# A change to a kernel

A Trainium2 kernel in raw Bass. Each change is traced through the code before it is run; then its result is given, and at the end why.

## The inputs

The reference program's inputs, by name, type and shape:

~~~text
x: float32 [128, 64, 128]
ctx_1024: float32 [128, 64, 128]
mask_BxSxS2_ik1: int32 [128, 64, 64]
L0_attn_Wq: float32 [128, 128]
L0_attn_Wk: float32 [128, 128]
L0_attn_Wv: float32 [128, 128]
L0_attn_Wo: float32 [128, 128]
L0_attn_norm_const: float32 [1, 16, 1, 1]
L0_xattn_Wq: float32 [128, 128]
L0_xattn_bq: float32 [128]
L0_xattn_Wk: float32 [128, 128]
L0_xattn_bk: float32 [128]
L0_xattn_Wv: float32 [128, 128]
L0_xattn_bv: float32 [128]
L0_xattn_Wo: float32 [128, 128]
L0_xattn_bo: float32 [128]
L0_ffn_w1: float32 [512, 128]
L0_ffn_conv_w: float32 [512, 1, 3]
L0_ffn_conv_b: float32 [512]
L0_ffn_w2: float32 [128, 512]
L1_attn_W_qkv: float32 [128, 384]
L1_attn_b_qkv: float32 [384]
L1_attn_A_qkv: float32 [128, 8]
L1_attn_B_qkv: float32 [8, 384]
L1_attn_W_proj: float32 [128, 128]
L1_attn_b_proj: float32 [128]
L1_attn_A_proj: float32 [128, 8]
L1_attn_B_proj: float32 [8, 128]
L1_xattn_Wq: float32 [16, 128, 8]
L1_xattn_Wk: float32 [16, 128, 8]
L1_xattn_Wv: float32 [16, 128, 8]
L1_xattn_Wu: float32 [128, 128]
L1_xattn_bu: float32 [128]
L1_ffn_router_w: float32 [128, 8]
L1_ffn_router_b: float32 [8]
L1_ffn_w1: float32 [8, 128, 1024]
L1_ffn_w2: float32 [8, 512, 128]
~~~

## The kernel

This version passes the check below. Parts that the changes do not touch are left out, as marked.

~~~python
from contextlib import ExitStack
from dataclasses import dataclass
import numpy as np
import concourse.bass as bass
from concourse import mybir
F32 = mybir.dt.float32
BF16 = mybir.dt.bfloat16
I32 = mybir.dt.int32
ALU = mybir.AluOpType
ACT = mybir.ActivationFunctionType
AX = mybir.AxisListType
P = 128
D = 128
S = 64
# ... lines 15 to 17 left out
QUARTER = P // 4
NPQ = NPAIR // 4
RING = 4
LEAD = 7
QROWS = NPQ * 2 * HD
VCOLS = 2 * (QROWS + HD)
F = 512
FC = F // P
X_FIRST = 8
CONV_BANK = 3
BSTEP = 32
BROWS = 2 * BSTEP + 1
E = 8
# ... lines 31 to 34 left out
C_ID, C_BLK, C_TRI, C_ONES, C_QM, C_KM, C_SEL, C_OZ, C_IOTA = 0, 128, 256, 384, 512, 514, 516, 772, 836
N_IOTA = 80
C_TOKEN = C_IOTA + N_IOTA
N_TILES = 64
C_N = C_TOKEN + N_TILES
R = D + 4
MEAN, RSTD, GATE, TOKEN = D, D + 1, D + 2, D + 3
REGION = N_TILES * P
FILL = 8
N_ROWS = E * REGION + FILL * P
GROUP = 8
XRING = 8
# ... lines 47 to 49 left out
def constants():
# ... lines 51 to 63 left out
        for h2 in range(2):
# ... lines 65 to 69 left out
class Core:
    def __init__(self, nc, nt):
        self.nc, self.nt, self.held = nc, nt, []
    def sem(self, name):
        self.held.append(self.nc.alloc_semaphore(name=name))
        return self.held[-1]
# ... lines 76 to 84 left out
def pipeline(eng, nt, lead, body, unroll=1):
# ... lines 86 to 93 left out
def pipeline_pairs(eng, nt, lead, body, unroll=4):
# ... lines 95 to 102 left out
def pipeline_ring(eng, nt, lead, body, ring=RING):
# ... lines 104 to 111 left out
def pipeline_groups(eng, nt, lead, first, trail, body, group=GROUP):
# ... lines 113 to 122 left out
class Raw:
    def __init__(self, nc, ctx):
        def sb(name, shape, dt=F32):
            return ctx.enter_context(nc.sbuf_tensor(name, shape, dt))
        self.lin = sb("w_raw_lin", [P, 4, D])
        self.cross = sb("w_raw_cross", [P, 4, D])
        self.w1n = sb("w1n", [P, FC, D])
        self.w2n = sb("w2n", [P, FC, P])
# ... lines 131 to 134 left out
        self.bv = sb("bv", [P, 2])
        self.conv_b = sb("conv_b", [BROWS, F])
        self.loaded = nc.alloc_semaphore(name="weights_loaded")
        self.count = 0
# ... lines 139 to 141 left out
def load_weights(nc, k, a, sp):
    raw = k.raw
    def one(c):
        return c.rearrange("(d one) -> d one", one=1)
    def row(c):
# ... lines 147 to 181 left out
def prepare_linear(nc, k, a):
    with ExitStack() as ctx:
        def sb(name, shape, dt=F32):
            return ctx.enter_context(nc.sbuf_tensor(name, shape, dt))
        raw = k.raw
        nconst = sb("nconst", [P, 2])
        sc = sb("sc_lin", [P, 1])
        pst = ctx.enter_context(nc.psum_tensor("pst_lin", [P, 512], F32))
        s = {n: k.sem("prep_lin_" + n) for n in ("const", "loaded", "nconst", "transposed", "sig", "vscale", "rows")}
        xv = a["x"].rearrange("(t b) s d -> (b s) t d", b=2)
        with nc.Block() as block:
            @block.sync
            def _(sp):
                for i, n in enumerate(("L0_attn_Wq", "L0_attn_Wk", "L0_attn_Wv", "L0_attn_Wo")):
                    sp.dma_start(raw.lin[:, i, :], a[n]).then_inc(s["loaded"], 16)
                sp.dma_start(k.x[:, 0:X_FIRST, :], xv[:, 0:X_FIRST, :]).then_inc(k.x_in, 16)
                sp.dma_start(k.x[:, X_FIRST:k.nt, :], xv[:, X_FIRST:k.nt, :]).then_inc(k.x_rest, 16)
            @block.scalar
            def _(act):
                act.dma_start(k.const[:, :], a["const"]).then_inc(s["const"], 16)
                with nc.allow_non_contiguous_dma(reason="one value for each head"):
                    act.dma_start(nconst[:, 0:1], a["L0_attn_norm_const"][0].rearrange("h a b -> h (a b)").unsqueeze(1)
                                  .broadcast_to([H, HD, 1])).then_inc(s["nconst"], 16)
                act.wait_ge(s["nconst"], 16)
                nc.scalar.activation(nconst[:, 1:2], nconst[:, 0:1], ACT.Sigmoid).then_inc(s["sig"], 1)
                act.wait_ge(s["sig"], 1)
                nc.scalar.activation(sc[:, 0:1], nconst[:, 1:2], ACT.Exp, scale=-float(np.log(S))).then_inc(s["vscale"], 1)
                act.wait_ge(s["transposed"], 1)
                nc.scalar.activation(k.w_lin[:, :], pst[:, 0:3 * P], ACT.Copy)
                nc.scalar.activation(k.w_lin_o[:, :], pst[:, 3 * P:4 * P], ACT.Copy)
            @block.tensor
            def _(pe):
                pe.wait_ge(s["const"], 16)
                pe.wait_ge(s["loaded"], 4 * 16)
                for i in range(4):
                    last = nc.tensor.transpose(pst[:, i * P:(i + 1) * P], raw.lin[:, i, :], k.const[:, C_ID:C_ID + P])
                last.then_inc(s["transposed"], 1)
            @block.vector
            def _(dve):
                nc.vector.memset(k.no_row[:, :, 0:TOKEN], 0.0)
                nc.vector.memset(k.no_row[:, :, TOKEN:R], NO_TOKEN).then_inc(s["rows"], 1)
                dve.wait_ge(s["const"], 16)
                nc.vector.tensor_copy(k.identb[:, :], k.const[:, C_ID:C_ID + P])
                dve.wait_ge(s["vscale"], 1)
                nc.vector.tensor_scalar(k.blk[:, :], k.const[:, C_BLK:C_BLK + P], sc[:, 0:1], None, ALU.mult)
def prepare(nc, k, a):
    with ExitStack() as ctx:
        def sb(name, shape, dt=F32):
            return ctx.enter_context(nc.sbuf_tensor(name, shape, dt))
        raw = k.raw
        wt = sb("w_scaled", [P, 2, F])
        wq = sb("w_tern", [P, 2, F], BF16)
        w1c = sb("w1_conv", [P, 3, FC, D])
        lora_at = sb("lora_at", [HD, 2, P])
        bvb = sb("bv_cols", [P, 2, P])
        part = [raw.conv_b] + [sb(f"bias_part{i}", [BROWS, F]) for i in range(2)]
# ... lines 238 to 247 stand in the diff
                act.wait_ge(s["lora_t"], 1)
                nc.scalar.activation(lora_at[:, :, :], pst[0:HD, 2, 0:2 * P].rearrange("p (a c) -> p a c", a=2),
                                     ACT.Copy).then_inc(s["lora_evac"], 1)
# ... lines 251 to 261 stand in the diff
                ident = k.const[:, C_ID:C_ID + P]
                for i in range(2):
                    last = nc.tensor.transpose(pst[0:HD, 2, i * P:(i + 1) * P], raw.lora_a[:, i, :], ident)
                last.then_inc(s["lora_t"], 1)
                for i in range(4):
                    last = nc.tensor.transpose(pst[:, 1, i * P:(i + 1) * P], raw.cross[:, i, :], ident)
                last.then_inc(s["transposed"], 1)
                pe.wait_ge(s["asum"], 1)
                nc.tensor.matmul(pst[:, 6, 0:2], k.const[:, C_ONES:C_ONES + P], asum[:, :], start=True, stop=True).then_inc(s["total"], 1)
                pe.wait_ge(s["lora_evac"], 1)
# ... lines 272 to 292 stand in the diff
                order = k.sem("prep_dve_order")
                def after(ins):
                    step[0] += 1
                    ins.then_inc(order, 1)
                    dve.wait_ge(order, step[0])
                dve.wait_ge(raw.loaded, raw.count)
# ... lines 299 to 334 stand in the diff
def layernorm_stats(nc, dve, k, n, ln):
    wait(dve, ln["rstd"], n)
    nc.vector.bn_stats(ln["st"][:, :], k.x[:, col(n), :].rearrange("p a d -> p (a d)")).then_inc(ln["stats"], 1)
def layernorm_var(nc, ln):
# ... lines 339 to 349 left out
def layernorm_memory(nc, k, ctx, tag):
# ... lines 351 to 353 left out
    for n in ("stats", "var", "vare", "rstd", "normed"):
        parts[n] = k.sem(f"{tag}_ln_{n}")
    return parts
def linear_attention(nc, k, a):
    with ExitStack() as ctx:
        def sb(name, shape, dt=F32):
            return ctx.enter_context(nc.sbuf_tensor("lin_" + name, shape, dt))
        def ps(name, w=512):
            return ctx.enter_context(nc.psum_tensor("lin_ps_" + name, [P, w], F32))
# ... lines 363 to 365 left out
        shift, minus = sb("ln_shift", [P, 1]), sb("ln_minus", [P, 2])
# ... lines 367 to 371 left out
        at = sb("at", [P, P])
# ... lines 373 to 377 left out
        nt = k.nt
# ... lines 379 to 381 left out
        with nc.Block() as block:
            @block.sync
            def _(sp):
                load_weights(nc, k, a, sp)
            @block.vector
            def _(dve):
# ... lines 388 to 432 left out
            def _(pool):
                pool.wait_ge(s["consts"], 1)
                def body(t):
                    if live(t + 7):
                        layernorm_rstd(nc, pool, t + 7, ln)
                        pool.wait_ge(ln["rstd"], t + 8)
                        nc.gpsimd.tensor_tensor(minus[:, 1:2], ln["mv"][:, 0:1], ln["r"][:, :], ALU.mult).then_inc(s["product"], 1)
                        pool.wait_ge(s["product"], t + 8)
                        nc.gpsimd.tensor_tensor(shift[:, :], minus[:, 0:1], minus[:, 1:2], ALU.mult).then_inc(s["shift"], 1)
                pipeline(pool, nt, 7, body)
            @block.scalar
            def _(act):
# ... lines 445 to 478 left out
            def _(pe):
                def body(t, q):
# ... lines 481 to 484 left out
                    if live(t + 2):
                        pe.wait_ge(s["qk"], t + 3)
                        pe.wait_ge(s["v_sb"], 2 * t + 6)
# ... lines 488 to 492 left out
                    if live(t + 4):
                        pe.wait_ge(s["xt_sb"], t + 5)
                        wait(pe, s["v_sb"], 2 * t + 6)
# ... lines 496 to 511 left out
class Segment:
    w: object
    bo: object
    bias_q: object
    bias_k: object
    ctx_in: object = None
    mask_in: object = None
    route: bool = False
# ... lines 520 to 525 stand in the diff
    with ExitStack() as ctx:
        def sb(name, shape, dt=F32):
            return ctx.enter_context(nc.sbuf_tensor(f"{tag}_{name}", shape, dt))
        def ps(name, w=512):
            return ctx.enter_context(nc.psum_tensor(f"{tag}_ps_{name}", [P, w], F32))
        ln = layernorm_memory(nc, k, ctx, tag)
        nt = k.nt
        last_seg = segs[-1]
        off = nt * (len(segs) - 1)
        total = nt * len(segs)
        cross, masked, route = last_seg.ctx_in is not None, last_seg.mask_in is not None, last_seg.route
        ctx_in, mask_in = last_seg.ctx_in, last_seg.mask_in
        xn = [sb(f"xn{i}", [P, D]) for i in range(2)]
        minus = sb("ln_minus", [P, 1])
# ... lines 540 to 546 left out
        vz = [sb(f"vz{i}", [P, 8, VCOLS]) for i in range(RING)]
# ... lines 548 to 551 left out
        if masked:
            mi = sb("mi", [P, 2, S], I32)
            mb = [sb(f"mb{i}", [P, 2, NPQ, S], BF16) for i in range(2)]
            twice = sb("twice", [P, 2, S], BF16)
        if route:
# ... lines 557 to 561 left out
            lg, lgb, eq, df, ex, cand, iota8, r1 = (sb("route_" + n, [P, GROUP, E]) for n in (
# ... lines 563 to 565 left out
            trib = sb("route_tri", [P, 2, P], BF16)
            mx8, idx8, sm8, gate8, posf = (sb("route_" + n, [P, GROUP]) for n in ("mx", "idx", "sm", "gate", "posf"))
            rk = sb("route_rank", [P, GROUP * E + E])
            base, base0, cnt, ends, onee = (sb("route_" + n, [P, E]) for n in ("base", "base0", "cnt", "ends", "one"))
            ne = k.nt + E - 1
            ge = sb("route_ge", [1, ne, E])
            own = sb("route_own", [1, 2, ne])
        ps_s = ctx.enter_context(nc.psum_tensor(f"{tag}_ps_s", [P, 4, 512], F32))
        ps_m, ps_j, ps_o, ps_w = ps("m"), ps("j"), ps("o"), ps("w")
        ps_y = ps_w[:, 0:D]
# ... lines 576 to 582 stand in the diff
        s = {n: k.sem(f"{tag}_{n}") for n in names}
        ident = k.const[:, C_ID:C_ID + P]
        qmask = k.const[:, C_QM:C_QM + 2]
        kmask = k.const[:, C_KM:C_KM + NPQ]
        def upper(parts):
            return parts[:, :, :].bitcast(BF16).rearrange("p j (c two) -> p j c two", two=2)[:, :, :, 1]
        def upper_of(rows):
            return rows.bitcast(BF16).rearrange("p (c two) -> p c two", two=2)[:, :, 1]
# ... lines 591 to 628 left out
        with nc.Block() as block:
            mid = between(nc, k, ctx, block, [ps_j[:, :], ps_s[:, 1, :], ps_s[:, 0, :], ps_w[:, :], ps_o[:, :]], s)
            @block.sync
            def _(sp):
                def body(t, before, first, masked):
                    if not isinstance(t, int) or 0 <= t + 5 < nt:
                        if not isinstance(t, int) or t + 5 > 0:
                            wait(sp, s["t_done"], t + before + 5)
                        elif before:
                            sp.wait_ge(s["t_done"], first)
                        sp.dma_start(cn[:, :], ctx_in[col(t + 5), :, :].rearrange("a p d -> p (a d)")).then_inc(s["ctx_in"], 16)
                    if masked and (not isinstance(t, int) or 0 <= t + 4 < nt):
                        wait(sp, s["mb"], t + 4)
                        for h2 in range(2):
                            sp.dma_start(mi[S * h2:S * h2 + S, :, :],
                                         mask_in[col(t + 4), :, :].rearrange("a (b q) d -> q (a b) d", b=2)
                                         ).then_inc(s["mask_in"], 16)
                pipeline(sp, nt, 6, lambda t: body(t, 0, 0, False))
                pipeline(sp, nt, 6, lambda t: body(t, off, nt, True))
            @block.vector
            def _(dve):
                for i, seg in enumerate(segs):
                    if seg.bias_q is None:
# ... lines 652 to 678 stand in the diff
                def body(t, r, g, seg, span):
# ... lines 680 to 685 stand in the diff
                            ps_s[:, 2 * hf:2 * hf + 2, 0:256].rearrange("p j (c x) -> p j c x", x=S), axis=AX.X,
                            op=ALU.max).then_inc(s["max_done"], 1)
                    if live(t + 3):
                        dve.wait_ge(s["visit_done"], visits(t, seg, span))
                        wait(dve, s["mt_done"], t + 3)
# ... lines 691 to 695 left out
                        nc.vector.tensor_tensor(mx[:, :, 4:8], mx[:, :, 0:4], upper(mx)[:, :, 0:4], ALU.subtract).then_inc(s["max_mid"], 1)
                        dve.wait_ge(s["max_mid"], t + 4)
                        nc.vector.tensor_tensor(mx[:, :, 8:12], mx[:, :, 4:8], upper(mx)[:, :, 4:8], ALU.subtract).then_inc(s["max_low"], 1)
# ... lines 699 to 702 left out
                    if live(t + LEAD):
                        if isinstance(t, int) and t in (nt - LEAD, nt + 1) and span[0] == nt:
                            dve.wait_ge(mid.s["x_done"], min(t, nt))
# ... lines 706 to 736 left out
                    if grouped(t, seg):
                        def after(n):
                            dve.wait_ge(s["order"], 16 * (g - 1) + n)
# ... lines 740 to 744 left out
                            nc.vector.tensor_reduce(mx8[:, :], lgb[:, :, :], axis=AX.X, op=ALU.max).then_inc(s["order"], 1)
                            after(2)
                            nc.vector.tensor_tensor(eq[:, :, :], lgb[:, :, :], over(mx8[:, :]), ALU.is_equal).then_inc(s["order"], 1)
                            nc.vector.tensor_tensor(df[:, :, :], lgb[:, :, :], over(mx8[:, :]), ALU.subtract).then_inc(s["order"], 1)
# ... lines 749 to 754 left out
                            nc.vector.tensor_reduce(idx8[:, :], cand[:, :, :], axis=AX.X, op=ALU.min).then_inc(s["order"], 1)
                            after(6)
                            nc.vector.tensor_tensor(hotb[:, :, :], cand[:, :, :], over(idx8[:, :]), ALU.is_equal).then_inc(s["order"], 1)
# ... lines 758 to 763 left out
                            nc.vector.tensor_reduce(sm8[:, :], ex[:, :, :], axis=AX.X, op=ALU.add).then_inc(s["order"], 1)
                            after(9)
                            nc.vector.reciprocal(gate8[:, :], sm8[:, :]).then_inc(s["order"], 1)
                        if r == 6:
                            dve.wait_ge(s["rk_sb"], g)
                            nc.vector.tensor_tensor(r1[:, :, :], rk[:, 0:GROUP * E].rearrange("p (t e) -> p t e", e=E),
                                                    base[:, :].unsqueeze(1).broadcast_to([P, GROUP, E]), ALU.add).then_inc(s["order"], 1)
                            after(11)
                            nc.vector.tensor_tensor(r1[:, :, :], r1[:, :, :], hotb[:, :, :], ALU.mult).then_inc(s["order"], 1)
                            nc.vector.tensor_tensor(base[:, :], base[:, :], rk[:, GROUP * E:], ALU.add).then_inc(s["order"], 1)
                            after(13)
                            nc.vector.tensor_reduce(posf[:, :], r1[:, :, :], axis=AX.X, op=ALU.add).then_inc(s["order"], 1)
                            after(14)
                            nc.vector.tensor_copy(k.xr[:, col(8 * (g - 1), GROUP), GATE], gate8[:, :]).then_inc(s["order"], 1)
                            nc.vector.tensor_copy(k.place[:, col(8 * (g - 1), GROUP)], posf[:, :]).then_inc(s["order"], 1)
                run(dve, body, mid.engines["dve"](dve))
                dve.wait_ge(s["x_done"], total)
                if route:
                    step = [0]
                    def then(ins):
                        step[0] += 1
                        ins.then_inc(s["totals"], 1)
                        dve.wait_ge(s["totals"], step[0])
                    dve.wait_ge(s["order"], 16 * (nt // GROUP))
# ... lines 788 to 793 left out
                    then(nc.vector.tensor_tensor(
                        ge[:, :, :], k.const[0:1, C_IOTA:C_IOTA + ne].unsqueeze(2).broadcast_to([1, ne, E]),
                        ends[0:1, :].unsqueeze(1).broadcast_to([1, ne, E]), ALU.is_ge))
                    then(nc.vector.tensor_reduce(own[:, 0, :], ge[:, :, :], axis=AX.X, op=ALU.add))
                    then(nc.vector.tensor_scalar(k.owner[:, :], own[:, 0, :], float(E - 1), None, ALU.min))
                    then(nc.vector.tensor_tensor(ge[:, :, :], ge[:, :, :], cnt[0:1, :].unsqueeze(1).broadcast_to([1, ne, E]), ALU.mult))
                    then(nc.vector.tensor_reduce(own[:, 0, :], ge[:, :, :], axis=AX.X, op=ALU.add))
                    then(nc.vector.scalar_tensor_tensor(own[:, 1, :], k.const[0:1, C_IOTA:C_IOTA + ne], float(P), own[:, 0, :],
                                                        ALU.mult, ALU.add))
# ... lines 803 to 816 stand in the diff
                        pool.wait_ge(s["rtail"], m + 1)
                        nc.gpsimd.indirect_dma_start(
                            out=k.x_sorted[:, :], out_offset=bass.IndirectOffsetOnAxis(ap=k.place[:, m:m + 1], axis=0),
                            in_=k.xr[:, m, :], in_offset=None).then_inc(s["scattered"], 16)
                    if live(t + 5):
                        pool.wait_ge(s["k_sb"], t + 6)
                        for b in range(2):
                            last = nc.gpsimd.tensor_tensor(
                                km[(r + 1) % RING][:, b, :, :], kt[:, b, :].unsqueeze(1).broadcast_to([P, NPQ, S]),
                                kmask.unsqueeze(2).broadcast_to([P, NPQ, S]), ALU.mult)
                        last.then_inc(s["km_done"], 1)
                    if routed(t - 1, seg):
# ... lines 829 to 834 left out
                        nc.gpsimd.tensor_tensor(pr2[:, :], mv[:, 0:1], mv[:, 1:2], ALU.mult).then_inc(s["rprod"], 1)
                        nc.gpsimd.tensor_copy(k.xr[:, n - 1, MEAN:RSTD + 1], mv[:, :]).then_inc(s["rtail"], 1)
                        pool.wait_ge(s["rprod"], n)
                        nc.gpsimd.tensor_tensor(sh[:, :], minus[:, :], pr2[:, :], ALU.mult).then_inc(s["rshift"], 1)
# ... lines 839 to 842 left out
                    if live(t + LEAD):
# ... lines 844 to 848 left out
                        wait(pool, s["t_done"], t + 6)
                        layernorm_scale(nc, pool, k, tile_of(t + LEAD, seg), ln, xn[(r + 1) % 2][:, :], ready_at=t + LEAD + 1
                                        ).then_inc(ln["normed"], 1)
                run(pool, body, mid.engines["pool"](pool), 2 * GROUP - 1)
                if route:
# ... lines 854 to 861 stand in the diff
                    n = t - off
                    def exponentials(hf):
                        nc.scalar.activation(pt[r % 2][:, 2 * hf:2 * hf + 2, :, :, :].rearrange("p j b h q -> p j (b h q)"),
                                             ps_s[:, 2 * hf:2 * hf + 2, 256:512], ACT.Exp).then_inc(s["exp_done"], 1)
                    if grouped(t, seg) and r == 3:
                        act.wait_ge(s["l_done"], 8 * g)
                        wait(act, s["x_done"], min(t, total))
                        wait(act, s["order"], 16 * (g - 2) + 1)
                        nc.scalar.activation(lg[:, :, :].rearrange("p t e -> p (t e)"), ps_l, ACT.Copy).then_inc(s["lg_sb"], 1)
# ... lines 871 to 877 left out
                    if grouped(t, seg) and r == 4:
                        act.wait_ge(s["order"], 16 * (g - 1) + 4)
                        nc.scalar.activation(ex[:, :, :], df[:, :, :], ACT.Exp).then_inc(s["ex_out"], 1)
                    if live(t + 5):
                        act.wait_ge(s["proj_done"], t + 6)
                        wait(act, s["km_done"], t + 5)
                        k_in = ps_j[:, P:2 * P].rearrange("p (b q) -> p b q", b=2)
                        bias_k = at(t + 5, seg).bias_k
                        if bias_k is None:
                            nc.scalar.activation(kt[:, :, :], k_in, ACT.Copy).then_inc(s["k_sb"], 1)
                        else:
                            nc.scalar.activation(kt[:, :, :], k_in, ACT.Identity, bias=bias_k).then_inc(s["k_sb"], 1)
                    if grouped(t, seg) and r == 5:
                        act.wait_ge(s["ranks"], g)
                        nc.scalar.activation(rk[:, :], ps_r, ACT.Copy).then_inc(s["rk_sb"], 1)
                    if live(t + 5):
                        q_in = ps_j[:, 0:P].rearrange("p (b q) -> p b q", b=2)
                        for h2 in range(2):
                            nc.scalar.activation(qm[(r + 1) % RING][:, :, h2, :], q_in, ACT.Identity,
                                                 bias=qb[:, number(t + 5, seg), h2:h2 + 1],
                                                 scale=qmask[:, h2:h2 + 1]).then_inc(s["q_sb"], 1)
                    lo, hi = 4 * P, 0
                    if live(t + 6):
                        act.wait_ge(s["t_done"], t + 7)
                        lo, hi = (CN if at(t + 6, seg).ctx_in is not None else XN), MT
                    if live(t + 3):
                        act.wait_ge(s["mt_done"], t + 4)
# ... lines 905 to 908 left out
                    if hi > lo:
                        nc.scalar.activation(xcts[r % 2][:, lo:hi], ps_m[:, lo:hi], ACT.Copy).then_inc(s["xct_sb"], 1)
                    if live(t + 5):
                        for g2 in range(NPQ):
                            rows = slice(S * g2, S * g2 + S)
                            out = vz[(r + 1) % RING][rows, :, :].rearrange("p m (h c) -> p m h c", h=2)
                            nc.scalar.activation(out[:, :, :, 2 * HD * g2:2 * HD * g2 + HD],
                                                 ps_j[rows, 2 * P:3 * P].rearrange("p (m h d) -> p m h d", m=8, h=2),
                                                 ACT.Copy).then_inc(s["v_sb"], 1)
                    if routed(t - 1, seg):
                        q = (r + 1) % 2
                        act.wait_ge(s["rshift"], n)
                        wait(act, s["rt_done"], n - 1)
                        nc.scalar.activation(xn2[:, :], k.x[:, col(n - 1), :].rearrange("p a d -> p (a d)"), ACT.Identity,
                                             bias=shift2[q][:, 0:1], scale=mv2[q][:, 1:2]).then_inc(s["rxn"], 1)
# ... lines 924 to 931 stand in the diff
                    def live(x):
                        return not isinstance(x, int) or span[0] <= x < span[1]
                    n = t - off
                    if isinstance(t, int) and span[0] == nt:
                        if t == nt - 5:
                            pe.wait_ge(mid.s["xt_sb"], nt)
                        if t == nt - 3:
                            pe.wait_ge(mid.s["g"], nt)
                        if t == nt - 1:
# ... lines 941 to 946 stand in the diff
                            rows = slice(S * (j // 2), S * (j // 2) + S)
                            if new:
                                nc.tensor.matmul(ps_s[:, j, 0:256], twice[rows, :, :].rearrange("p h c -> p (h c)"),
                                                 m[rows, :, :, :].rearrange("p b g c -> p (b g c)"),
# ... lines 951 to 958 left out
                    if new:
                        pe.wait_ge(s["km_done"], t + 4)
                        pe.wait_ge(s["q_sb"], 2 * t + 8)
# ... lines 962 to 971 left out
                    if new:
                        for b in range(2):
                            for j in range(4):
                                rows = slice(QUARTER * j, QUARTER * j + QUARTER)
# ... lines 976 to 979 left out
                    if old:
                        for b in range(2):
                            for j in range(4):
                                rows = slice(QUARTER * j, QUARTER * j + QUARTER)
# ... lines 984 to 989 left out
                        for b in range(2):
                            for j in range(4):
                                rows = slice(QUARTER * j, QUARTER * j + QUARTER)
# ... lines 993 to 1011 left out
                    if live(t + 5):
# ... lines 1013 to 1021 left out
                        for b in range(2):
                            for c in range(4):
                                rows = slice(QUARTER * c, QUARTER * c + QUARTER)
# ... lines 1025 to 1083 left out
def bit_ffn(nc, k, ctx, block, banks, left):
    def sb(name, shape, dt=F32):
        return ctx.enter_context(nc.sbuf_tensor("ffn_" + name, shape, dt))
    ln = layernorm_memory(nc, k, ctx, "ffn")
    nt = k.nt
    xr, xq, xd = (sb(n, [P, D]) for n in ("xr", "xq", "xd"))
    xn = [sb(f"xn{i}", [P, D]) for i in range(2)]
    shift = sb("ln_shift", [P, 1])
    minus = sb("ln_minus", [P, 2])
    xdt = [sb(f"xdt{i}", [P, 3, 2, S]) for i in range(RING)]
    am = [sb(f"am{i}", [P, 1]) for i in range(2)]
    step = [sb(f"step{i}", [P, 1]) for i in range(2)]
# ... lines 1096 to 1103 left out
    ps_gq = banks[4][:, 0:256].bitcast(BF16)
    names = ["consts", "product", "shift", "am0", "step0", "sc0", "xr", "xq", "xd", "xt_done", "xt_sb", "h_done",
         "g", "am1", "step1", "sc1", "r2", "gr", "gq", "gqt_done", "gqt_sb", "y_done", "x_done"]
    s = {n: k.sem("ffn_" + n) for n in names}
# ... lines 1108 to 1121 stand in the diff
                dve.wait_ge(left["x_done"], nt - 6)
            if isinstance(t, int) and t == 0:
                dve.wait_ge(left["x_done"], nt)
            if live(t + 7):
# ... lines 1126 to 1134 left out
            if live(t + 2):
                dve.wait_ge(s["am1"], t + 3)
                wait(dve, s["r2"], t + 2)
                nc.vector.tensor_scalar(step[1][:, :], am[1][:, :], 1e-5, 1.0 / 127.0, ALU.max,
                                        ALU.mult).then_inc(s["step1"], 1)
                dve.wait_ge(s["step1"], t + 3)
                nc.vector.reciprocal(sc[1][:, :], step[1][:, :]).then_inc(s["sc1"], 1)
            if live(t):
# ... lines 1143 to 1145 left out
                nc.vector.scalar_tensor_tensor(xs, ps_y[:, 0:D], r2[:, col(t)], xs, ALU.mult, ALU.add).then_inc(s["x_done"], 1)
# ... lines 1147 to 1162 left out
                nc.vector.tensor_scalar(xr[:, :], xn[r % 2][:, :], sc[0][:, 0:1], ROUND, ALU.mult, ALU.add).then_inc(s["xr"], 1)
# ... lines 1164 to 1166 left out
    def on_pool(pool):
# ... lines 1168 to 1178 left out
    def on_act(act):
        def body(t, r):
# ... lines 1181 to 1184 left out
            if live(t + 2):
                act.wait_ge(s["sc1"], t + 3)
                wait(act, s["gq"], t + 2)
                nc.scalar.activation(gr[:, :], g[:, :], ACT.Identity, bias=round_up[:, 0:1],
                                     scale=sc[1][:, 0:1]).then_inc(s["gr"], 1)
# ... lines 1190 to 1210 left out
    def on_pe(pe):
        def body(t, r):
            if isinstance(t, int) and t == -5:
                pe.wait_ge(left["k_sb"], nt)
                pe.wait_ge(left["q_sb"], 2 * nt)
                pe.wait_ge(left["v_sb"], 2 * nt)
# ... lines 1217 to 1236 left out
            if live(t + 3):
                pe.wait_ge(s["xt_sb"], t + 4)
                wait(pe, s["g"], t + 2)
                nc.tensor.matmul(ps_h[(r + 1) % 2][:, :], k.conv_ones[:, :], k.conv_rows[:, :], start=True, stop=False)
                for j in range(3):
                    last = nc.tensor.matmul(ps_h[(r + 1) % 2][:, :], xdt[(r + 3) % RING][:, j, :, :].rearrange("p b q -> p (b q)"),
                                            k.w1t[:, j, :, :].rearrange("p c h -> p (c h)"),
                                            start=False, stop=j == 2)
                last.then_inc(s["h_done"], 1)
            if live(t + 5):
                pe.wait_ge(s["xd"], t + 6)
# ... lines 1248 to 1254 stand in the diff
    def sb(name, shape, dt=F32):
        return ctx.enter_context(nc.sbuf_tensor("exp_" + name, shape, dt))
    xg = [sb(f"xg{i}", [P, R]) for i in range(XRING)]
    w1b = [sb(f"w1b{i}", [P, 2 * F]) for i in range(WRING)]
# ... lines 1259 to 1269 left out
    s = {n: k.sem("exp_" + n) for n in names}
# ... lines 1271 to 1274 left out
    def _(sp):
        sp.wait_ge(totals, TOTALS)
        def weights(t, r, free=0):
            e = sp.value_load(k.owner[0:1, col(t)], min_val=0, max_val=E - 1)
            wait(sp, s["up_done"], free)
            sp.dma_start(w1b[r % WRING][:, :], w1[bass.ds(e, 1), :, :].rearrange("one d f -> d (one f)")
                         ).then_inc(s[f"w_in{r % WRING}"], 16)
        for t in range(3):
            weights(t, t)
        sp.wait_ge(scattered, 16 * nt)
        def body(t, r):
            if live(t + 4):
                first = sp.value_load(k.first_row[0:1, col(t + 4)], min_val=0, max_val=N_ROWS - P)
                wait(sp, s["t_done"], t + 3)
                sp.dma_start(xg[(r + 4) % XRING][:, :], k.x_sorted[bass.ds(first, P), :]).then_inc(s[f"x_in{r % 2}"], 16)
            if live(t + 3) and (not isinstance(t, int) or t >= 0):
                weights(t + 3, r + 3, t)
        pipeline_ring(sp, ne, 4, body, XRING)
    @block.scalar
    def _(act):
        nc.scalar.activation(warm[:, :], k.const[:, C_ONES:C_ONES + 1], ACT.Silu)
        def body(t, r):
            if live(t + 2):
                act.wait_ge(s["t_done"], t + 3)
                wait(act, s["up_done"], t + 1)
                nc.scalar.activation(xt[r % 2][:, :], ps_t[:, 0:P], ACT.Copy).then_inc(s["t_sb"], 1)
            if live(t + 1):
                q = (r + 1) % 2
                act.wait_ge(s["gate_done"], t + 2)
                wait(act, s["hg"], t)
                nc.scalar.activation(sa[q][:, :], ps_g[q][:, :], ACT.Silu).then_inc(s["silu"], 1)
        pipeline_ring(act, ne, 4, body, XRING)
    @block.vector
    def _(dve):
        def body(t, r):
            if live(t + 3):
                row = xg[(r + 3) % XRING]
                q = (r + 1) % 2
                dve.wait_ge(s[f"x_in{q}"], 8 * (t + 3 - q) + 16)
                wait(dve, s["t_done"], t + 3)
                nc.vector.tensor_scalar(xn[:, :], row[:, 0:D], row[:, MEAN:MEAN + 1], row[:, RSTD:RSTD + 1],
                                        ALU.subtract, ALU.mult).then_inc(s["xn"], 1)
            if live(t + 1):
                q = (r + 1) % 2
                dve.wait_ge(s["silu"], t + 2)
                dve.wait_ge(s["up_done"], t + 2)
                wait(dve, s["y_done"], t)
                nc.vector.tensor_tensor(hg[q][:, :], sa[q][:, :], ps_u[q][:, :], ALU.mult).then_inc(s["hg"], 1)
            if live(t):
                row = xg[r % XRING]
                q = r % 2
                wait(dve, s[f"stored{q}"], 8 * (t - q))
                dve.wait_ge(s["y_done"], t + 1)
                nc.vector.scalar_tensor_tensor(y[q][:, :], ps_y[q][:, 0:D], row[:, GATE:GATE + 1], row[:, 0:D],
                                               ALU.mult, ALU.add)
                nc.vector.tensor_scalar(token[q][:, :], row[:, TOKEN:TOKEN + 1], 1.0, None,
                                        ALU.mult).then_inc(s["y_sb"], 1)
        pipeline_ring(dve, ne, 4, body, XRING)
    @block.gpsimd
    def _(pool):
        last_token = pool.to_reg(nt * P - 1)
        def body(t, q):
            if live(t):
                wait(pool, s["carried"], t)
                pool.wait_ge(s["y_sb"], t + 1)
                nc.gpsimd.tensor_tensor(carrier[:, :], k.const[:, C_ONES:C_ONES + 1],
                                        k.const[:, C_ONES:C_ONES + 1], ALU.add).then_inc(s["carried"], 1)
                nc.gpsimd.indirect_dma_start(
                    out=out_v[:, :], out_offset=bass.IndirectOffsetOnAxis(ap=token[q][:, :], axis=0),
                    in_=y[q][:, :], in_offset=None, bounds_check=last_token, oob_is_err=False
                ).then_inc(s[f"stored{q}"], 16)
        pipeline_pairs(pool, ne, 3, body)
        for q in range(2):
            pool.wait_ge(s[f"stored{q}"], 16 * ((ne + 1 - q) // 2))
    @block.tensor
    def _(pe):
# ... lines 1351 to 1357 left out
                nc.tensor.transpose(ps_t[:, 0:P], xn[:, :], k.const[:, C_ID:C_ID + P]).then_inc(s["t_done"], 1)
# ... lines 1359 to 1381 left out
def decoder(nc, a, out):
    nt = a["x"].shape[0] // 2
    with ExitStack() as ctx:
        def sb(name, shape, dt=F32):
            return ctx.enter_context(nc.sbuf_tensor(name, shape, dt))
        k = Core(nc, nt)
        k.xr = sb("x_sb", [P, nt, R])
        k.x = k.xr[:, :, 0:D]
        k.const = sb("const_sb", [P, C_N])
        k.identb = sb("identb", [P, P], BF16)
# ... lines 1392 to 1397 left out
        k.conv_w = sb("conv_w", [P, FC, 3])
        k.conv_rows = sb("conv_rows", [BROWS, F], BF16)
        k.conv_ones = sb("conv_ones", [BROWS, P], BF16)
        k.wscale = sb("wscale", [P, 2])
        k.w1t = sb("w1t", [P, 3, FC, P])
# ... lines 1403 to 1413 left out
        k.raw = Raw(nc, early)
# ... lines 1415 to 1453 left out
~~~

## The check

Each version is built for the chip and then run in the instruction-level simulator with its race detector on. The run must end, and the outputs must be finite and agree with the reference within bounds. A version can fail by a data race, a semaphore race, a deadlock, NaN or inf, wrong values, a read of memory that it has not written, or a refusal by the build. The simulator fills memory that was never written with NaN and refuses most reads of bytes that still belong to an earlier tile.

## Change 1, to the kernel above

~~~diff
--- before.py
+++ after.py
@@ -238,10 +238,11 @@
         rounded = sb("bias_rounded", [BROWS, F], BF16)
         asum = sb("asum", [P, 2])
         sc = sb("sc", [P, 2])
+        cw = sb("conv_scaled", [P, FC, 3])
         pst = ctx.enter_context(nc.psum_tensor("pst", [P, 8, 512], F32))
         s = {n: k.sem("prep_" + n) for n in (
-            "transposed", "evacuated", "lora", "lora_t", "lora_evac", "eff", "asum", "total", "v", "tern", "tern_t",
-            "conv", "conv_t", "bvb")}
+            "transposed", "evacuated", "lora", "lora_t", "lora_evac", "eff", "asum", "total", "v", "tern1", "tern2", "tern_t",
+            "conv0", "conv1", "conv2", "conv_t0", "conv_t1", "conv_t2", "bvb")}
         with nc.Block() as block:
             @block.scalar
             def _(act):
@@ -251,11 +252,33 @@
                 act.wait_ge(s["transposed"], 1)
                 nc.scalar.activation(k.wa[0][:, :, :], pst[:, 1, :].rearrange("p (a c) -> p a c", a=4),
                                      ACT.Copy).then_inc(s["evacuated"], 1)
+                act.wait_ge(s["tern1"], 1)
+                for c in range(FC):
+                    last = nc.scalar.activation(w1c[:, 1, c, :], wq[:, 0, c * P:(c + 1) * P], ACT.Copy, scale=cw[:, c, 1:2])
+                last.then_inc(s["conv1"], 1)
+                for j in (0, 2, 1):
+                    act.wait_ge(s[f"conv_t{j}"], 1)
+                    nc.scalar.activation(k.w1t[:, j, :, :], pst[:, CONV_BANK + j, :].rearrange("p (c h) -> p c h", c=FC), ACT.Copy)
                 act.wait_ge(s["tern_t"], 1)
                 nc.scalar.activation(k.w2t[:, :, :].rearrange("p c n -> p (c n)"), pst[:, 7, 0:256].bitcast(BF16), ACT.Copy)
-                for j in range(3):
-                    act.wait_ge(s["conv_t"], j + 1)
-                    nc.scalar.activation(k.w1t[:, j, :, :], pst[:, CONV_BANK + j, :].rearrange("p (c h) -> p c h", c=FC), ACT.Copy)
+            @block.gpsimd
+            def _(pool):
+                step = [0]
+                order = k.sem("prep_pool_order")
+                def after(ins):
+                    step[0] += 1
+                    ins.then_inc(order, 1)
+                    pool.wait_ge(order, step[0])
+                pool.wait_ge(raw.loaded, raw.count)
+                nc.gpsimd.tensor_copy(bvb[:, :, :], raw.bv[:, :].unsqueeze(2).broadcast_to([P, 2, P])).then_inc(s["bvb"], 1)
+                nc.gpsimd.memset(k.conv_ones[:, :], 1.0)
+                after(nc.gpsimd.memset(k.conv_rows[:, :], 0.0))
+                for i in range(3):
+                    row = slice(BSTEP * i, BSTEP * i + 1)
+                    after(nc.gpsimd.tensor_copy(k.conv_rows[row, :], part[i][row, :]))
+                    if i < 2:
+                        after(nc.gpsimd.tensor_copy(rounded[:, :], part[i][:, :]))
+                        after(nc.gpsimd.tensor_tensor(part[i + 1][:, :], part[i][:, :], rounded[:, :], ALU.subtract))
             @block.tensor
             def _(pe):
                 pe.wait_ge(raw.loaded, raw.count)
@@ -272,21 +295,24 @@
                 nc.tensor.matmul(pst[:, 0, 0:3 * P], lora_at[:, 0, :], raw.lora_b[:, 0:3 * P], start=True, stop=True)
                 nc.tensor.matmul(pst[:, 0, 3 * P:4 * P], lora_at[:, 1, :], raw.lora_b[:, 3 * P:4 * P],
                                  start=True, stop=True).then_inc(s["lora"], 1)
-                pe.wait_ge(s["tern"], 1)
-                psb = pst[:, 7, 0:256].bitcast(BF16)
-                for c in range(FC):
-                    last = nc.tensor.transpose(psb[:, c * P:(c + 1) * P], wq[:, 1, c * P:(c + 1) * P], k.identb[:, :])
-                last.then_inc(s["tern_t"], 1)
-                for j in range(3):
-                    pe.wait_ge(s["conv"], j + 1)
+                def taps(j):
+                    pe.wait_ge(s[f"conv{j}"], 1)
                     for c in range(FC):
                         last = nc.tensor.transpose(pst[:, CONV_BANK + j, c * P:(c + 1) * P], w1c[:, j, c, :], ident)
-                    last.then_inc(s["conv_t"], 1)
+                    last.then_inc(s[f"conv_t{j}"], 1)
+                taps(0)
                 pe.wait_ge(s["evacuated"], 1)
                 pe.wait_ge(s["eff"], 1)
                 pe.wait_ge(s["bvb"], 1)
                 nc.tensor.matmul(pst[:, 6, P:2 * P], bvb[:, 0, :], k.wa[0][:, 3, :], start=True, stop=True)
                 nc.tensor.matmul(pst[:, 6, 2 * P:3 * P], bvb[:, 1, :], k.wa[1][:, 3, :], start=True, stop=True).then_inc(s["v"], 1)
+                taps(2)
+                taps(1)
+                pe.wait_ge(s["tern2"], 1)
+                psb = pst[:, 7, 0:256].bitcast(BF16)
+                for c in range(FC):
+                    last = nc.tensor.transpose(psb[:, c * P:(c + 1) * P], wq[:, 1, c * P:(c + 1) * P], k.identb[:, :])
+                last.then_inc(s["tern_t"], 1)
             @block.vector
             def _(dve):
                 step = [0]
@@ -299,36 +325,32 @@
                 nc.vector.tensor_reduce(asum[:, 0:1], raw.w1n[:, :, :], axis=AX.XY, op=ALU.add, apply_absolute_value=True)
                 nc.vector.tensor_reduce(asum[:, 1:2], raw.w2n[:, :, :], axis=AX.XY, op=ALU.add,
                                         apply_absolute_value=True).then_inc(s["asum"], 1)
-                nc.vector.tensor_copy(bvb[:, :, :], raw.bv[:, :].unsqueeze(2).broadcast_to([P, 2, P])).then_inc(s["bvb"], 1)
-                nc.vector.memset(k.conv_ones[:, :], 1.0)
-                after(nc.vector.memset(k.conv_rows[:, :], 0.0))
-                for i in range(3):
-                    row = slice(BSTEP * i, BSTEP * i + 1)
-                    nc.vector.tensor_copy(k.conv_rows[row, :], part[i][row, :])
-                    if i < 2:
-                        after(nc.vector.tensor_copy(rounded[:, :], part[i][:, :]))
-                        after(nc.vector.tensor_tensor(part[i + 1][:, :], part[i][:, :], rounded[:, :], ALU.subtract))
                 dve.wait_ge(s["total"], 1)
                 after(nc.vector.tensor_scalar(k.wscale[:, :], pst[:, 6, 0:2], 1.0 / (F * D), 1e-5, ALU.mult, ALU.max))
                 after(nc.vector.reciprocal(sc[:, 0:2], k.wscale[:, :]))
-                for i, w in enumerate((raw.w1n, raw.w2n)):
+                def ternary(i, w):
                     after(nc.vector.tensor_scalar(wt[:, i, :], w[:, :, :].rearrange("p a b -> p (a b)"), sc[:, i:i + 1],
                                                   ROUND, ALU.mult, ALU.add))
                     after(nc.vector.tensor_scalar(wt[:, i, :], wt[:, i, :], ROUND, -1.0, ALU.subtract, ALU.max))
-                    after(nc.vector.tensor_scalar(wq[:, i, :], wt[:, i, :], 1.0, None, ALU.min))
-                for j in range(3):
+                    return nc.vector.tensor_scalar(wq[:, i, :], wt[:, i, :], 1.0, None, ALU.min).then_inc(s[f"tern{i + 1}"], 1)
+                def tap(j):
                     for c in range(FC):
-                        last = nc.vector.tensor_scalar(w1c[:, j, c, :], wq[:, 0, c * P:(c + 1) * P], k.wscale[:, 0:1],
-                                                       k.conv_w[:, c, j:j + 1], ALU.mult, ALU.mult)
-                        if j == 0 and c == 0:
-                            last.then_inc(s["tern"], 1)
-                    last.then_inc(s["conv"], 1)
+                        last = nc.vector.tensor_scalar(w1c[:, j, c, :], wq[:, 0, c * P:(c + 1) * P], cw[:, c, j:j + 1], None,
+                                                       ALU.mult)
+                    last.then_inc(s[f"conv{j}"], 1)
+                nc.vector.tensor_scalar(cw[:, :, :].rearrange("p c j -> p (c j)"), k.conv_w[:, :, :].rearrange("p c j -> p (c j)"),
+                                        k.wscale[:, 0:1], None, ALU.mult)
+                ternary(0, raw.w1n)
+                dve.wait_ge(s["tern1"], 1)
+                tap(0)
                 dve.wait_ge(s["lora"], 1)
                 for i in range(3):
                     nc.vector.scalar_tensor_tensor(k.wa[1][:, i, :], pst[:, 0, i * P:(i + 1) * P], 2.0,
                                                    raw.w_qkv[:, i * D:(i + 1) * D], ALU.mult, ALU.add)
                 nc.vector.scalar_tensor_tensor(k.wa[1][:, 3, :], pst[:, 0, 3 * P:4 * P], 2.0, raw.w_proj[:, :],
                                                ALU.mult, ALU.add).then_inc(s["eff"], 1)
+                tap(2)
+                ternary(1, raw.w2n)
                 dve.wait_ge(s["v"], 1)
                 nc.vector.tensor_tensor(k.bo[:, 0:2, :], pst[:, 6, P:3 * P].rearrange("p (a c) -> p a c", a=2),
                                         k.bo[:, 0:2, :], ALU.add)
@@ -520,6 +542,7 @@
 @dataclass
 class Between:
     constants: object
+    zeros: object
     engines: object
     s: object
 def softmax_attention(nc, k, tag, segs, after, between):
@@ -576,7 +599,7 @@
         ps_l = ps_w[:, D:D + GROUP * E]
         rank_w = GROUP * E
         ps_r = ps_j[:, 3 * P:3 * P + rank_w + E]
-        names = ["consts", "product", "t_done", "mt_done", "xct_sb", "proj_done", "q_sb", "k_sb", "km_done", "v_sb",
+        names = ["consts", "v_zero", "late_consts", "twice", "product", "t_done", "mt_done", "xct_sb", "proj_done", "q_sb", "k_sb", "km_done", "v_sb",
                  "visit_done", "max_done", "max_mid", "max_low", "exp_done", "av_done", "rden", "norm_done", "y_done", "biased", "x_done"] + [
                  "rstats", "rmv", "rve", "rpow", "rprod", "rshift", "rtail", "rxn", "rt_done", "l_done", "lg_sb", "order",
                  "ex_out", "ranks", "rk_sb", "scattered", "totals"] * route + ["ctx_in"] * cross + ["mask_in", "mb"] * masked
@@ -652,27 +675,10 @@
                         nc.vector.memset(qb[:, i, :], 0.0)
                     else:
                         nc.vector.tensor_tensor(qb[:, i, :], qmask, seg.bias_q.broadcast_to([P, 2]), ALU.mult)
-                for i in range(RING):
-                    nc.vector.memset(vz[i][:, :, :], 0.0)
                 nc.vector.memset(mx[:, :, :], 0.0)
                 nc.vector.memset(ln["eps"][:, :], LN_EPS)
                 nc.vector.memset(ln["half"][:, :], -0.5)
                 nc.vector.memset(minus[:, :], -1.0).then_inc(s["consts"], 1)
-                if masked:
-                    for h2 in range(2):
-                        rows = slice(S * h2, S * h2 + S)
-                        nc.vector.tensor_copy(twice[rows, :, :], k.const[rows, C_ID + S * h2:C_ID + S * h2 + S].unsqueeze(1)
-                                              .broadcast_to([S, 2, S]))
-                if route:
-                    nc.vector.tensor_copy(trib[:, 0, :], k.const[:, C_TRI:C_TRI + P])
-                    nc.vector.tensor_copy(trib[:, 1, :], k.const[:, C_ONES:C_ONES + P])
-                    nc.vector.tensor_copy(iota8[:, :, :], k.const[:, C_IOTA:C_IOTA + E].unsqueeze(1).broadcast_to([P, GROUP, E]))
-                    nc.vector.memset(onee[:, :], 1.0)
-                    nc.vector.tensor_copy(k.xr[:, :, TOKEN], k.const[:, C_TOKEN:C_TOKEN + nt])
-                    nc.vector.tensor_scalar(base0[:, :], k.const[:, C_IOTA:C_IOTA + E], float(REGION), None, ALU.mult)
-                    nc.vector.tensor_scalar(base[:, :], k.const[:, C_IOTA:C_IOTA + E], float(REGION), None,
-                                            ALU.mult).then_inc(s["consts"], 1)
-                    dve.wait_ge(s["consts"], 2)
                 mid.constants()
                 def over(ap):
                     return ap.unsqueeze(2).broadcast_to([P, GROUP, E])
@@ -680,6 +686,14 @@
                     def live(x):
                         return not isinstance(x, int) or span[0] <= x < span[1]
                     n = t - off
+                    if isinstance(t, int) and t == nt:
+                        dve.wait_ge(s["late_consts"], 1)
+                    if masked and isinstance(t, int) and t == RING:
+                        for h2 in range(2):
+                            rows = slice(S * h2, S * h2 + S)
+                            last = nc.vector.tensor_copy(twice[rows, :, :], k.const[rows, C_ID + S * h2:C_ID + S * h2 + S].unsqueeze(1)
+                                                         .broadcast_to([S, 2, S]))
+                        last.then_inc(s["twice"], 1)
                     def largest(hf):
                         nc.vector.tensor_reduce(
                             mx[:, 2 * hf:2 * hf + 2, 0:4],
@@ -803,14 +817,29 @@
                     then(nc.vector.tensor_copy(k.first_row[:, :], own[:, 1, :]))
             @block.gpsimd
             def _(pool):
-                pool.wait_ge(s["consts"], 2 if route else 1)
+                for i in range(RING):
+                    last = nc.gpsimd.memset(vz[i][:, :, :], 0.0)
+                last.then_inc(s["v_zero"], 1)
+                pool.wait_ge(s["consts"], 1)
                 pool.wait_ge(mid.s["consts"], 1)
                 if route:
                     pool.wait_ge(k.zeroed, 16)
+                def late_constants():
+                    if route:
+                        nc.gpsimd.tensor_copy(trib[:, 0, :], k.const[:, C_TRI:C_TRI + P])
+                        nc.gpsimd.tensor_copy(trib[:, 1, :], k.const[:, C_ONES:C_ONES + P])
+                        nc.gpsimd.tensor_copy(iota8[:, :, :], k.const[:, C_IOTA:C_IOTA + E].unsqueeze(1).broadcast_to([P, GROUP, E]))
+                        nc.gpsimd.memset(onee[:, :], 1.0)
+                        nc.gpsimd.tensor_copy(k.xr[:, :, TOKEN], k.const[:, C_TOKEN:C_TOKEN + nt])
+                        for b0 in (base0, base):
+                            last = nc.gpsimd.tensor_scalar(b0[:, :], k.const[:, C_IOTA:C_IOTA + E], float(REGION), None, ALU.mult)
+                        last.then_inc(s["late_consts"], 1)
                 def body(t, r, g, seg, span):
                     def live(x):
                         return not isinstance(x, int) or span[0] <= x < span[1]
                     n = t - off
+                    if isinstance(t, int) and t == RING:
+                        late_constants()
                     if routed(t - 15, seg):
                         m = n - 15
                         pool.wait_ge(s["order"], 16 * (m // GROUP) + 16)
@@ -854,8 +883,10 @@
                     pool.wait_ge(s["scattered"], 16 * nt)
             @block.scalar
             def _(act):
-                act.wait_ge(s["consts"], 2 if route else 1)
+                mid.zeros()
+                act.wait_ge(s["consts"], 1)
                 act.wait_ge(mid.s["consts"], 1)
+                act.wait_ge(s["v_zero"], 1)
                 def body(t, r, g, seg, span):
                     def live(x):
                         return not isinstance(x, int) or span[0] <= x < span[1]
@@ -924,8 +955,9 @@
                 run(act, body, mid.engines["act"](act))
             @block.tensor
             def _(pe):
-                pe.wait_ge(s["consts"], 2 if route else 1)
+                pe.wait_ge(s["consts"], 1)
                 pe.wait_ge(mid.s["consts"], 1)
+                pe.wait_ge(s["v_zero"], 1)
                 if route:
                     pe.wait_ge(k.expert_weights, 48)
                 def body(t, r, g, seg, span):
@@ -941,6 +973,9 @@
                             pe.wait_ge(mid.s["gqt_sb"], nt)
                         if t == nt:
                             pe.wait_ge(mid.s["x_done"], nt)
+                    if isinstance(t, int) and t == nt:
+                        pe.wait_ge(s["late_consts"], 1)
+                        pe.wait_ge(s["twice"], 1)
                     def score_mask(hi, new):
                         m = mb[(r + new) % 2]
                         for j in (0, 2, 1, 3):
@@ -1108,14 +1143,14 @@
     ident = k.const[:, C_ID:C_ID + P]
     def live(n):
         return not isinstance(n, int) or 0 <= n < nt
+    def zeros():
+        for i in range(RING):
+            nc.scalar.activation(xdt[i][:, :, :, :].rearrange("p j b q -> p (j b q)"), k.const[:, 0:3 * P], ACT.Copy, scale=0.0)
     def constants():
         nc.vector.memset(ln["eps"][:, :], LN_EPS)
         nc.vector.memset(ln["half"][:, :], -0.5)
         nc.vector.memset(round_up[:, :], ROUND)
-        nc.vector.memset(minus[:, 0:1], -1.0)
-        for i in range(RING):
-            last = nc.vector.memset(xdt[i][:, :, :, :], 0.0)
-        last.then_inc(s["consts"], 1)
+        nc.vector.memset(minus[:, 0:1], -1.0).then_inc(s["consts"], 1)
     def on_dve(dve):
         def body(t, r):
             if isinstance(t, int) and t == -7:
@@ -1248,7 +1283,7 @@
                 wait(pe, s["xt_sb"], t + 5)
                 nc.tensor.transpose(ps_xt[:, 0:P], xd[:, :], ident).then_inc(s["xt_done"], 1)
         return body
-    return Between(constants, {"dve": on_dve, "pool": on_pool, "act": on_act, "pe": on_pe}, s)
+    return Between(constants, zeros, {"dve": on_dve, "pool": on_pool, "act": on_act, "pe": on_pe}, s)
 def experts(nc, k, ctx, block, scattered, totals, banks, out, w1):
     nt = k.nt
     ne = nt + E - 1
~~~

### Trace

1. Hunks in order.
   - `prepare` setup: adds `cw` [P, 3·FC] and splits `tern`, `conv`, `conv_t` into eight semaphores.
   - ACT: builds `w1c[:, 1]` and evacuates conv banks 3, 5, 4, then bank 7.
   - GpSimd: new block with `bvb`, `conv_ones`, `conv_rows`, `rounded`, `part`.
   - PE: `taps(0)`, the `v` matmuls, `taps(2)`, `taps(1)`, then the `tern2` transposes.
   - DVE: `cw`, `ternary(0)`, `tap(0)`, `eff`, `tap(2)`, `ternary(1)`.
   - `Between`: new field `zeros`. Attention: `v_zero`, `late_consts`, `twice`; the zeroing of `vz` and the routing constants move to GpSimd.
   - `twice` stays on DVE and moves to `t == RING`. ACT calls `mid.zeros()`. `consts` now reaches 1. `bit_ffn`: `xdt` is zeroed by ACT, and `consts` rides on the memset of `minus`.

2. Does `cw` exist before it is read? DVE writes it from `k.wscale`, whose write passed through `after(...)`, and from `k.conv_w`, read behind `dve.wait_ge(raw.loaded, raw.count)`. It carries no increment. `tern1` comes from a later DVE instruction, past two `after` round trips. VectorE is a strict FIFO, so `tern1` at 1 covers `cw` for ACT's `scale=cw[:, c, 1:2]` and, through `dve.wait_ge(s["tern1"], 1)`, for DVE's `tap(0)`.

3. Same-engine read-after-write in `ternary`: both `wt` steps pass through `after`, and the third step carries `tern1` or `tern2`. `tap(0)` waits for `tern1`. `tap(2)` reads `wq[:, 0]` and `cw`, both older than that wait. The PE reads `wq[:, 1]` after `tern2`.

4. Can the four queues of `prepare` lock?
   - DVE: `asum`; wait `total`; `tern1`, `conv0`; wait `lora`; `eff`, `conv2`, `tern2`; wait `v`.
   - PE: `lora_t`, `transposed`, wait `asum`, `total`, wait `lora_evac`, `lora`, wait `conv0`, `evacuated`, `eff`, `bvb`, then `v`, then waits `conv2`, `conv1`, `tern2`.
   - ACT: `lora_evac`, `evacuated`, wait `tern1`, `conv1`, then waits `conv_t0`, `conv_t2`, `conv_t1`, `tern_t`.
   - `conv1` stands right behind the wait for `tern1` and comes before ACT blocks on `conv_t0`, and `conv_t0` stands right behind the wait for `conv0`, after PE's waits for `asum` and `lora_evac`. PE issues taps 0, 2, 1, the order in which ACT waits. Each wait points back to something already issued, so no cycle forms.

5. PSUM banks: taps use 3 + j, so banks 3, 4, 5; ACT reads bank 3 + j only after `conv_t{j}`, when PE is on another bank. Bank 7 is written after `tern2` and read after `tern_t`. Bank 6 is read by DVE for `wscale` before `eff`, and PE writes its next columns only after `eff`. No two engines meet in a bank.

6. New ACT operand: `ACT.Copy` on bf16 `wq` with a [128,1] fp32 scale. The Trainium skill's ScalarE page says scale may be an immediate or a per-partition pointer; it does not single out Copy as refusing it. Since `wq` is -1, 0 or 1, `wq*(wscale*conv_w)` equals the former two-step product apart from the sign of zero.

7. GpSimd block: does it read unordered data? It waits for `raw.loaded`. `memset(k.conv_rows)`, each row copy, each `rounded` copy and each subtraction go through `after`, so the three-part chain is serial. `bvb` has its own increment. No operand is PSUM. Rows 0, 32, 64 lie inside the 65 rows.

8. `vz`: GpSimd memsets four buffers and increments `v_zero`; ACT, which writes `vz`, and PE both wait for 1 before their bodies. ACT's writes cannot be overtaken by the zeroing.

9. `consts` drops from 2 to 1, and every wait printed in the attention block is changed to 1. The removed `dve.wait_ge(s["consts"], 2)` also held DVE behind its own memset of `mx`. DVE's first `mx` reduction consumes PE scores, and PE began only after `consts` at 1, which is on a later memset than `mx`. That chain replaces the wait.

10. `xdt`: width 3·2·64 = 384 = 3·P, matching `k.const[:, 0:3 * P]`, which is a fully loaded constant area, so scaling by 0.0 gives zero if its values are finite; `C_ID`, `C_BLK`, `C_TRI` are mask-like. PE reads `xdt` only after `xt_sb`, which stands for a finished ACT evacuation, later in ACT's FIFO than `zeros`. ACT's own overwrite comes in the middle phase, after many ACT→PE→ACT round trips in the first segment. No unordered overlap remains.

11. Is `twice` ready when PE first uses it? The tests `km_done` at `t + 4` and `q_sb` at `2 * t + 8` show that `new` concerns tile t + 3, so the last segment's first mask matmul comes at t = off − 3 (three segments here, so off = 2·nt), while `pe.wait_ge(s["twice"], 1)` stands at t = nt. So the wait comes first. Earlier still, at t = nt − 3, PE executes `pe.wait_ge(mid.s["g"], nt)`. The middle phase's `g` for the last tile depends on DVE's middle-phase work, which follows DVE's first segment, where `twice` was written at t = 4. So the order exists through the new wait, and through that chain as well.

12. `late_consts`: readers are DVE's routing (`iota8`, `base`, `onee`) and PE's `trib`, all for routed tiles after nt, behind waits at t = nt. The scatter reads `TOKEN` after `s["order"]`, which follows DVE's wait. The write of `k.xr[:, :, TOKEN]` at t = 4 touches column 131 only, outside `k.x` and the MEAN, RSTD and GATE columns.

13. Does an integer `t == RING` occur, on both DVE and GpSimd? If 4 fell only inside a runtime loop, `late_consts` and `twice` would stay 0 and the waits at nt would hang. `run` and `pipeline_groups` are left out, so this cannot be decided. `t == nt` as an integer is already used by PE, and `nt + 1` by DVE, so integer trips do extend past a segment's start in the second span.

14. `twice` also needs `masked`, and `late_consts` needs `route`. The single call with `between`, the mask DMA pass at `off` and the routed tail fit a last segment with both set.

15. Weighing. No printed line gives a race, a cycle or an unwritten read. The riskiest new access is PE's read of `twice` at t = off − 3, closed by `pe.wait_ge(s["twice"], 1)` at t = nt. The remaining doubt is the unseen trip structure around `t == RING`, whose failure would be a hang. The forecast is a pass.

Verdict before the run: it passes the check (chance of passing: 69 in 100).

### Result

The version passed the check. It also gave the right result on a Trainium2 chip.

## Why change 1 passed

A near version failed with a data race:

~~~text
RaceCondition: Serialization hazard (Pool instruction with Q7 core 0 reading SBUF partitions 32-47 then Pool instruction with Q7 core 2 reading SBUF partitions 32-47): the earlier instruction is Pool instruction #268 and engine Pool is only synchronized with Pool instructions through #267 when the current instruction issues; two Q7 cores both reading, or both writing, the same 16 SBUF partitions at the same time can corrupt data and hang the Pool engine (seen on trn2 hardware). Make the Pool engine wait for the earlier instruction's completion before it issues the current one.
Earlier instruction:
[cut]
~~~

From that version to this one (the hunks that bear on the fault; 2 others are left out):

~~~diff
--- before.py
+++ after.py
@@ -276,5 +276,5 @@
                 for i in range(3):
                     row = slice(BSTEP * i, BSTEP * i + 1)
-                    nc.gpsimd.tensor_copy(k.conv_rows[row, :], part[i][row, :])
+                    after(nc.gpsimd.tensor_copy(k.conv_rows[row, :], part[i][row, :]))
                     if i < 2:
                         after(nc.gpsimd.tensor_copy(rounded[:, :], part[i][:, :]))
@@ -689,4 +689,10 @@
                     if isinstance(t, int) and t == nt:
                         dve.wait_ge(s["late_consts"], 1)
+                    if masked and isinstance(t, int) and t == RING:
+                        for h2 in range(2):
+                            rows = slice(S * h2, S * h2 + S)
+                            last = nc.vector.tensor_copy(twice[rows, :, :], k.const[rows, C_ID + S * h2:C_ID + S * h2 + S].unsqueeze(1)
+                                                         .broadcast_to([S, 2, S]))
+                        last.then_inc(s["twice"], 1)
                     def largest(hf):
                         nc.vector.tensor_reduce(
@@ -820,9 +826,4 @@
                     pool.wait_ge(k.zeroed, 16)
                 def late_constants():
-                    if masked:
-                        for h2 in range(2):
-                            rows = slice(S * h2, S * h2 + S)
-                            nc.gpsimd.tensor_copy(twice[rows, :, :], k.const[rows, C_ID + S * h2:C_ID + S * h2 + S].unsqueeze(1)
-                                                  .broadcast_to([S, 2, S]))
                     if route:
                         nc.gpsimd.tensor_copy(trib[:, 0, :], k.const[:, C_TRI:C_TRI + P])
~~~

The change puts the bias split on GpSimd, whose Q7 cores are not ordered with one another by program order. At `i = 1` the row copy reads `part[1][32:33, :]`, an operand starting at partition 32, so Q7 core 0 serves partitions 32-47. The next Pool instruction, the `rounded` copy, reads `part[1]` from partition 0 over 65 rows, where core 2 serves 32-47.

The near version issued that row copy without `after(...)`. Its message reports exactly this: core 0, then core 2, both reading 32-47, with the Pool engine synchronized only through the instruction before. The message does not name the lines, but this pair fits.

`after(nc.gpsimd.tensor_copy(k.conv_rows[row, :], part[i][row, :]))` makes Pool wait for completion first. The rule comes from the message: two Q7 cores must not both read, or both write, the same 16 partitions at once. The Trainium skill warns that consecutive Pool instructions are no barrier between cores, though its example is a stale read.

In the passing kernel these copies ran on VectorE.

The near version also copied `twice` on GpSimd; its second half starts at partition 64 and is followed by a full-height `trib` copy. By the same rule that looks exposed (not run to that point). This version moves the copy to `nc.vector.tensor_copy`.

The trace in hindsight. The forecast was right. Step 7 decided it: it listed "each row copy" as passing through `after`, so the serial chain was checked. It gave the data chain as the reason and never asked which Q7 core reads which partitions, so the real hazard was closed without being named; step 15 placed the greatest risk at `twice` on PE instead. Step 13 rested on left-out lines: the finished run settles that integer `t == RING` is reached on DVE and GpSimd, since PE's waits on `late_consts` and `twice` were met. The `xdt` ordering in step 10 and the `g` chain in step 11 also lean partly on left-out lines; the race detector found nothing there.

To carry over. When elementwise work moves from VectorE to GpSimd, list the start partition of each operand: neighbouring Pool instructions with different starts that read the same 16 partitions, or both write them, need a completion wait between them even if no data flows between them.
